# A change to a kernel

A Trainium2 kernel in raw Bass. Each change is traced through the code before it is run; then its result is given, and at the end why.

## The inputs

From the reference program:

~~~python
kernel_name = 'mk_perceiver_d1_seqx_r2_68bc5c'
~~~

The reference program's inputs, by name, type and shape:

~~~text
x: float32 [8, 64, 512]
ctx_1024: float32 [8, 1601, 512]
L0_xattn_W: float32 [512, 512]
L0_xattn_b: float32 [512]
L0_attn_wq: float32 [512, 1024]
L0_attn_wk: float32 [512, 1024]
L0_attn_wv: float32 [512, 1024]
L0_attn_wo: float32 [1024, 512]
L0_attn_proj: float32 [64, 64]
L0_attn_w1: float32 [512, 2048]
L0_attn_b1: float32 [2048]
L0_attn_w2: float32 [2048, 512]
L0_attn_b2: float32 [512]
L0_attn_g1: float32 [512]
L0_attn_beta1: float32 [512]
L0_attn_g2: float32 [512]
L0_attn_beta2: float32 [512]
L0_ffn_w_router: float32 [512, 8]
L0_ffn_w0: float32 [8, 512, 1024]
L0_ffn_w1: float32 [8, 512, 1024]
L0_ffn_wo: float32 [8, 1024, 512]
~~~

## The kernel

This version passes the check below. Parts that the changes do not touch are left out, as marked.

~~~python
import concourse.bass as bass
from concourse import mybir
from contextlib import ExitStack
def perceiver_block(nc, ins, out):
    f32, f32r = mybir.dt.float32, mybir.dt.float32r
    ACT = mybir.ActivationFunctionType
    ALU = mybir.AluOpType
    AX = mybir.AxisListType
    P = 128
    B, S, D = ins["x"].shape
    KEYS = ins["ctx_1024"].shape[1]
    NT = B * S // P
    KD = D // P
    CH = 4
    FULL = KEYS // P
    NC = FULL // CH + 1
    REM = KEYS - FULL * P
    REMP = REM + REM % 2
    NKT = FULL + 1
    assert FULL % CH == 0 and REM > 0
    EPS = 1e-5
    H, DH = 16, 64
    HD = H * DH
    FF = ins["L0_attn_w1"].shape[1]
    E, _, FE = ins["L0_ffn_w0"].shape
    OV = 7
    NB = E + OV
    RING = 3
# ... lines 29 to 32 left out
    with ExitStack() as ctx:
        def sb(name, shape, dt=f32, scope=ctx):
            return scope.enter_context(nc.sbuf_tensor(name, shape, dt))
        def sem(name):
            return ctx.enter_context(nc.semaphore(name))
        bank = [ctx.enter_context(nc.psum_tensor(f"bank{i}", [P, 512], f32)) for i in range(8)]
# ... lines 39 to 93 left out
        zeros = sb("zeros", [P, D])
        ones = sb("ones", [P, P])
        before = sb("before", [P, P])
# ... lines 97 to 101 left out
        x1n = sb("x1n", [P, NT, D], f32, layer)
# ... lines 103 to 109 left out
        proj2 = sb("proj2", [P, P], f32, late)
# ... lines 111 to 117 left out
        v1 = sb("v1", [P, NT, H, DH + 1], f32, late)
        at = [sb(f"at{i}", [P, 4, P], f32, late) for i in range(2)]
        oT_hi = sb("oT_hi", [P, HD // P, P], f32r, late)
        oT_lo = sb("oT_lo", [P, HD // P, P], f32r, late)
# ... lines 122 to 165 left out
        xs = nc.dram_tensor("slots_x", [(NB + 1) * P, D], f32).ap()
        ys = nc.dram_tensor("slots_y", [NB * P, D], f32).ap()
# ... lines 168 to 172 left out
        var_ready, rstd_ready, pn_ready = sem("var_ready"), sem("rstd_ready"), sem("pn_ready")
# ... lines 174 to 186 left out
        avT_hi_ready, avT_lo_ready, xo_done, x1_ready = sem("avT_hi_ready"), sem("avT_lo_ready"), sem("xo_done"), sem("x1_ready")
        stored = sem("stored")
        zeros_ready, slots_zeroed, router_loaded, index_ready, order_ready = sem("zeros_ready"), sem("slots_zeroed"), sem("router_loaded"), sem("index_ready"), sem("order_ready")
# ... lines 190 to 205 left out
        vec_loaded, vec2_loaded = sem("vec_loaded"), sem("vec2_loaded")
        proj_loaded, proj_zero, proj_hi_ready, proj_lo_ready, mask_ready = sem("proj_loaded"), sem("proj_zero"), sem("proj_hi_ready"), sem("proj_lo_ready"), sem("mask_ready")
# ... lines 208 to 210 left out
        v_done, v_ready, v_one = sem("v_done"), sem("v_ready"), sem("v_one")
        a_done, a_ready, o_done, o_ready = sem("a_done"), sem("a_ready"), sem("o_done"), sem("o_ready")
        oT_done, oT_hi_ready, oT_lo_ready = sem("oT_done"), sem("oT_hi_ready"), sem("oT_lo_ready")
        ao_done, xa_ready = sem("ao_done"), sem("xa_ready")
        up_done, gelu_ready, gl_hi_ready, gl_lo_ready, dn_done, x2_ready = sem("up_done"), sem("gelu_ready"), sem("gl_hi_ready"), sem("gl_lo_ready"), sem("dn_done"), sem("x2_ready")
        def unit(name, half, rows=False):
            w = ins[name].rearrange("(k p) n -> p k n", p=P)
            return w[:, KD * half:KD * (half + 1), :] if rows else w[:, :, 512 * half:512 * (half + 1)]
        UNITS = [unit(f"L0_attn_{n}", half) for n in ("wq", "wk", "wv") for half in range(2)]
# ... lines 220 to 222 left out
        NU = len(UNITS)
        USED = [(z_done, 4 * (u + 1)) for u in range(4)] + [(v_done, NT), (v_done, 2 * NT), (ao_done, NT), (ao_done, NT)]
        for i in range(FF // 512):
            USED += [(up_done, 4 * (i + 1)), (dn_done, 4 * (i + 1))]
        def upper(u):
            return w_hi_ready[u % RING], u // RING + 1
        def lower(u):
            return w_lo_ready[u % RING], u // RING + 1
        EU = 6
        POOL_UNITS = (4, 5)
        def expert_unit(e, j):
            w = ins["L0_ffn_" + ("w0", "w1", "w0", "w1", "wo", "wo")[j]]
            w = w[bass.ds(e, 1), :, :].rearrange("o (k p) n -> p (o k) n", p=P)
            return w[:, KD * (j - 4):KD * (j - 3), :] if j >= 4 else w[:, :, 512 * (j // 2):512 * (j // 2 + 1)]
        def turn_of(e, j):
            before = len(range(j, NU, RING)) if j < RING else 0
            return before + e + 1
        def expert_blocks(engine, e):
            most = NB - 1 if isinstance(e, int) else NB - 2
            return [engine.value_load(blocks[0:1, i, bass.ds(e, 1)], min_val=0, max_val=most) for i in range(2)]
        TB = [bank[0], bank[1], bank[2]]
        SB = [bank[3], bank[4]]
        PB = [bank[5], bank[6]]
        VB = bank[7]
        G = FULL + 1
        LO_STEPS = (2, 1, 1, 1)
        PT_SPLIT = [(0, 8), (8, NKT)]
        def groups(c):
            if c < NC - 1:
                return [(CH * c + k, [k]) for k in range(KD)]
            return [(G - 1, list(range(KD)))]
        def width(c):
            return CH * P if c < NC - 1 else REM
        def t_bank(g):
            return TB[g % len(TB)]
        def t_before(b, g):
            if g >= len(TB):
                return G * b + g - len(TB) + 1
            if isinstance(b, int) and b == 0:
                return None
            last = max(h for h in range(G) if h % len(TB) == g)
            return G * (b - 1) + last + 1
        block = ctx.enter_context(nc.Block())
        @block.sync
        def _(sp):
            sp.dma_start(xt[:, :, :], x_v).then_inc(x_loaded, 16)
            sp.dma_start(Wn[:, :, :], ins["L0_xattn_W"].rearrange("(k p) h -> p k h", p=P)).then_inc(W_loaded, 16)
            with nc.allow_non_contiguous_dma(reason="512 bias values, once"):
                sp.dma_start(b_col[:, :], ins["L0_xattn_b"].rearrange("(k p) -> p k", p=P)).then_inc(b_loaded, 16)
            def load_ctx(b, c):
                src = ins["ctx_1024"][b]
                if c < NC - 1:
                    src = src[0:FULL * P, :].rearrange("(p j) d -> p j d", j=FULL)[:, CH * c:CH * (c + 1), :]
                    dst = raw[b % 2][:, CH * c:CH * (c + 1), :]
                else:
                    src, dst = src[FULL * P:KEYS, :], raw[b % 2][0:REM, FULL, :]
                sp.dma_start(dst, src).then_inc(ctx_loaded[b % 2][c], 16)
# ... lines 280 to 290 left out
            sp.dma_start(b_bc[:, :], ins["L0_xattn_b"].partition_broadcast(P)).then_inc(b_loaded, 16)
            sp.wait_ge(x1_ready, NT)
            for name, dst in (("g1", gain), ("beta1", shift), ("b2", b2_bc)):
                sp.dma_start(dst[:, :], ins[f"L0_attn_{name}"].partition_broadcast(P)).then_inc(vec_loaded, 16)
            for u in range(NU):
                if u == 8:
                    sp.wait_ge(xT_lo_ready, KD)
                    for name, dst in (("g2", gain), ("beta2", shift)):
                        sp.dma_start(dst[:, :], ins[f"L0_attn_{name}"].partition_broadcast(P)).then_inc(vec2_loaded, 16)
                if u >= RING:
                    sp.wait_ge(*lower(u - RING))
                sp.dma_start(w_raw[u % RING][:, :, :], UNITS[u]).then_inc(w_loaded[u % RING], 16)
                if u == 0:
                    with nc.allow_non_contiguous_dma(reason="bias values by partition, once"):
                        sp.dma_start(b1_col[:, :], ins["L0_attn_b1"].rearrange("(f p) -> p f", p=P)).then_inc(b1_loaded, 16)
                    sp.wait_ge(proj_zero, 1)
                    for s in range(2):
                        sp.dma_start(proj2[DH * s:DH * (s + 1), DH * s:DH * (s + 1)], ins["L0_attn_proj"]).then_inc(proj_loaded, 16)
            sp.dma_start(w_router[:, :, :], ins["L0_ffn_w_router"].rearrange("(k p) e -> p k e", p=P)).then_inc(router_loaded, 16)
            sp.wait_ge(zeros_ready, 1)
            sp.dma_start(xs.rearrange("(n p) d -> p n d", p=P), zeros[:, :].unsqueeze(1).to_broadcast([P, NB + 1, D])).then_inc(slots_zeroed, 16)
            sp.dma_start(ys[E * P:NB * P, :].rearrange("(n p) d -> p n d", p=P), zeros[:, :].unsqueeze(1).to_broadcast([P, OV, D])).then_inc(slots_zeroed, 16)
            def load_expert(e):
                for j in range(EU):
                    if not (isinstance(e, int) and j >= RING):
                        sp.wait_ge(e_lo_ready[j], turn_of(e, j) - 1)
                    sp.dma_start(e_raw[j][:, :, :], expert_unit(e, j)).then_inc(e_loaded[j], 16)
                    if isinstance(e, int) and j == RING - 1:
                        sp.wait_ge(x2_ready, NT)
# ... lines 320 to 322 left out
            sp.wait_ge(xo_ready, NT)
            sp.dma_start(out_v, xt[:, :, :]).then_inc(stored, 16)
            sp.wait_ge(stored, 16)
        @block.gpsimd
        def _(pool):
            steps = [0]
            def link(ins_):
                steps[0] += 1
                ins_.then_inc(pool_step, 1)
                pool.wait_ge(pool_step, steps[0])
# ... lines 333 to 336 left out
            pool.wait_ge(var_ready, 1)
            nc.gpsimd.tensor_tensor(rstd[:, :], rstd[:, :], mhalf[:, :], ALU.pow).then_inc(rstd_ready, 1)
            def take_pw(b, par):
                if not (isinstance(b, int) and b < 2):
                    pool.wait_ge(qk_done, NC * (b - 1))
                nc.gpsimd.tensor_copy(pw[par][:, :, :], pw_all[:, :, bass.ds(b, 1), :].rearrange("p k o m -> p k (o m)").bitcast(f32))\
                    .then_inc(pw_ready, 1)
            def split_ctx(b, par, c):
                first, last = CH * c, min(CH * (c + 1), NKT)
                pool.wait_ge(nat_hi_ready, NKT * b + last)
                nc.gpsimd.tensor_tensor(nat_lo[:, first:last, :], raw[par][:, first:last, :],
                                        nat_hi[:, first:last, :].bitcast(f32), ALU.subtract).then_inc(nat_lo_ready[c], 1)
            def stage(b, par, queries=True, following=True):
                split_ctx(b, par, 2)
                split_ctx(b, par, 3)
                if queries:
                    take_pw(b + 2, par)
                if following:
                    split_ctx(b + 1, 1 - par, 1)
# ... lines 356 to 361 left out
            with pool.Fori(0, B // 2 - 2) as i:
                stage(2 * i + 1, 1)
                stage(2 * i + 2, 0)
            stage(B - 3, 1)
            stage(B - 2, 0, queries=False)
            stage(B - 1, 1, queries=False, following=False)
            def root(count, t):
                pool.wait_ge(var_ready, count)
                nc.gpsimd.tensor_tensor(rstd[:, t:t + 1], rstd[:, t:t + 1], mhalf[:, t:t + 1], ALU.pow).then_inc(rstd_ready, 1)
            for t in range(NT):
                root(2 * t + 2, t)
                root(2 * t + 3, t)
            pool.wait_ge(x1_ready, NT)
            link(nc.gpsimd.memset(mask[:, :], 1.0))
            link(nc.gpsimd.affine_select(out=mask[:, :], in_=mask[:, :], compare_op=ALU.is_ge, fill=0.0, base=0,
                                         pattern=[[1, P]], channel_multiplier=-1))
            nc.gpsimd.affine_select(out=mask[:, S:P], in_=mask[:, S:P], compare_op=ALU.is_ge, fill=0.0, base=-S,
                                    pattern=[[0, P - S]], channel_multiplier=1).then_inc(mask_ready, 1)
            nc.gpsimd.iota(e_int[:, :], pattern=[[1, E]], base=0, channel_multiplier=0).then_inc(index_ready, 1)
            link(nc.gpsimd.memset(ones[:, :], 1.0))
            nc.gpsimd.affine_select(out=before[:, :], in_=ones[:, :], compare_op=ALU.is_gt, fill=0.0, base=0,
# ... lines 383 to 387 left out
            pool.wait_ge(var_ready, 3 * NT + 2)
            nc.gpsimd.tensor_tensor(rstd[:, :], rstd[:, :], mhalf[:, :], ALU.pow).then_inc(rstd_ready, 1)
            def split_w(e, j):
                pool.wait_ge(e_hi_ready[j], turn_of(e, j))
                nc.gpsimd.tensor_tensor(e_lo[j][:, :, :], e_raw[j][:, :, :], e_hi[j][:, :, :].bitcast(f32),
                                        ALU.subtract).then_inc(e_lo_ready[j], 1)
# ... lines 394 to 410 left out
        def _(act):
# ... lines 412 to 436 left out
            def low_scores(b, c):
                act.wait_ge(qk_done, NC * b + c + 1)
                if not (isinstance(b, int) and b == 0 and c < 2):
                    act.wait_ge(s_ready, NC * b + c - 1)
                nc.scalar.activation(sc_low[c % 2][:, 0:width(c)], SB[c % 2][S:2 * S, 0:width(c)], ACT.Copy).then_inc(s_low, 1)
            def take_av(b):
                act.wait_ge(avt_done, b + 1)
                nc.scalar.activation(avT[:, :, bass.ds(S * b, S)], VB[:, 0:KD * S].rearrange("p (k s) -> p k s", k=KD),
                                     ACT.Copy).then_inc(avt_ready, 1)
            def prob_parts(b):
                for h, (t0, t1) in enumerate(PT_SPLIT):
                    act.wait_ge(pt_done, 2 * b + h + 1)
                    if not (isinstance(b, int) and b == 0):
                        act.wait_ge(pv_done, NC * b)
                    nc.scalar.activation(pT[:, t0:t1, 0:S], PB[h][:, 0:(t1 - t0) * S].rearrange("p (j s) -> p j s", s=S),
                                         ACT.Copy).then_inc(pt_hi, 1)
            def exps(b, par):
                act.wait_ge(max_ready, b + 1)
                if not (isinstance(b, int) and b < 2):
                    act.wait_ge(rinv_ready, b - 1)
                nc.scalar.activation(sc[par][0:S, 0:KEYS], sc[par][0:S, 0:KEYS], ACT.Exp, bias=nbias[par][:, :],
                                     accum_out=rsum[par][:, :]).then_inc(exp_done, 1)
            def split_tiles(b, par, tiles):
                for j in tiles:
                    if j % CH == 0:
                        c = j // CH
                        act.wait_ge(ctx_loaded[par][c], 16 * (b // 2 + 1) if isinstance(b, int) else 16 * ((b - par) // 2 + 1))
                        if not (isinstance(b, int) and b == 0):
                            act.wait_ge(pv_done, NC * (b - 1) + c + 1)
                    nc.scalar.activation(nat_hi[:, j, :], raw[par][:, j, :], ACT.Copy).then_inc(nat_hi_ready, 1)
            def take_low_values(b):
                act.wait_ge(pv_done, NC * (b + 1))
                nc.scalar.activation(pv_low[:, :], VB[S:2 * S, :], ACT.Copy).then_inc(pv_low_ready, 1)
            def scale_values(b):
                act.wait_ge(rinv_ready, b + 1)
                act.wait_ge(av_sum, b + 1)
                nc.scalar.activation(av[0:S, :], pv_low[:, :], ACT.Copy, scale=rinv[:, :]).then_inc(av_ready, 1)
            def stage(b, par, scores=True, values=True, earlier=True, ahead=True):
                n, npar = b + 1, 1 - par
                def tiles(*js):
                    if values:
                        split_tiles(b, par, js)
# ... lines 479 to 528 left out
            nc.scalar.activation(avT_hi[:, :, :], avT[:, :, :], ACT.Copy).then_inc(avT_hi_ready, 1)
            def split_w(u):
                act.wait_ge(w_loaded[u % RING], 16 * (u // RING + 1))
                if u >= RING:
                    act.wait_ge(*USED[u - RING])
                nc.scalar.activation(w_hi[u % RING][:, :, :], w_raw[u % RING][:, :, :], ACT.Copy).then_inc(w_hi_ready[u % RING], 1)
            def upper_xT(n):
                for k in range(KD):
                    act.wait_ge(xT_done, KD * n + k + 1)
                    nc.scalar.activation(xT_hi[:, k, :], bank[k][:, :], ACT.Copy).then_inc(xT_hi_ready, 1)
            act.wait_ge(proj_loaded, 32)
            nc.scalar.activation(proj2_hi[:, :], proj2[:, :], ACT.Copy).then_inc(proj_hi_ready, 1)
            split_w(0)
            upper_xT(0)
            split_w(1)
            split_w(2)
            def upper_z(n):
                act.wait_ge(z_done, n + 1)
                if n >= 2:
                    act.wait_ge(f_done, n - 1)
                nc.scalar.activation(z_hi[n % 2][:, :], bank[n % 2][:, :], ACT.Copy).then_inc(z_hi_ready, 1)
            def exp_neg(n):
                act.wait_ge(neg_ready, n + 1)
                nc.scalar.activation(neg[n % 2][:, :], neg[n % 2][:, :], ACT.Exp).then_inc(e_ready, 1)
# ... lines 553 to 566 left out
            for t in range(NT):
                for half in range(2):
                    act.wait_ge(oT_done, 2 * t + half + 1)
                    if t >= 1:
                        act.wait_ge(ao_done, t)
                    nc.scalar.activation(oT_hi[:, 4 * half:4 * (half + 1), :], bank[4 + half][:, :].rearrange("p (k n) -> p k n", n=P),
                                         ACT.Copy).then_inc(oT_hi_ready, 1)
# ... lines 574 to 588 left out
            def split_e(e, j, wait):
                act.wait_ge(e_loaded[j], 16 * turn_of(e, j))
                act.wait_ge(*wait)
                nc.scalar.activation(e_hi[j][:, :, :], e_raw[j][:, :, :], ACT.Copy).then_inc(e_hi_ready[j], 1)
# ... lines 593 to 601 left out
            def load_rows(b):
                nc.scalar.dma_start(xg[:, :], xs[bass.ds(b * P, P), :]).then_inc(xg_loaded, 16)
            def upper_rows(b):
                act.wait_ge(xgT_done, b + 1)
                nc.scalar.activation(xgT_hi[:, :, :], bank[7][:, :].rearrange("p (k n) -> p k n", n=P), ACT.Copy).then_inc(xgT_hi_ready, 1)
            def silu(b, half):
                act.wait_ge(unit_done[2 * half], b + 1)
                nc.scalar.activation(sg[half][:, :], bank[2 * half][:, :], ACT.Silu).then_inc(silu_ready, 1)
            def upper_hidden(b, half):
                act.wait_ge(hmT_done, 2 * b + half + 1)
                nc.scalar.activation(hmT_hi[half][:, :, :], bank[4 + half][:, :].rearrange("p (k n) -> p k n", n=P),
                                     ACT.Copy).then_inc(hmT_hi_ready, 1)
            def expert_block(b, e, again=False, last=False):
                def split(j):
                    if not again and not last:
                        split_e(e + 1, j, (unit_done[j], b + 1))
# ... lines 618 to 633 left out
                act.wait_ge(y_ready, b + 2)
                nc.scalar.dma_start(ys[bass.ds(b * P, P), :], yb[:, :]).then_inc(last_y_stored if last else y_stored, 16)
            act.wait_ge(slots_ready, 4)
            act.wait_ge(scattered, 16 * 2 * NT)
# ... lines 638 to 652 left out
        def _(dve):
            steps = [0]
            def link(ins_):
                steps[0] += 1
                ins_.then_inc(dve_step, 1)
                dve.wait_ge(dve_step, steps[0])
# ... lines 659 to 667 left out
            link(last)
            nc.vector.tensor_scalar(rstd[:, :], mv[:, :, 1], EPS, None, ALU.add).then_inc(var_ready, 1)
            dve.wait_ge(rstd_ready, 1)
            for t in range(NT):
                nc.vector.tensor_scalar(pn[:, t, :], xt[:, t, :], mv[:, t, 0:1], rstd[:, t:t + 1],
# ... lines 673 to 683 left out
            def evacuate(b, c, between=()):
                for (g, ks), after in zip(groups(c), tuple(between) + (None,) * KD):
                    dve.wait_ge(t_hi, G * b + g + 1)
                    n = width(c) if len(ks) == 1 else REMP
                    nc.vector.tensor_tensor(ct_lo[c % 2][:, ks[0]:ks[-1] + 1, 0:n],
                                            t_bank(g)[:, :].rearrange("p (k n) -> p k n", k=len(ks))[:, :, 0:n],
                                            ct_hi[c % 2][:, ks[0]:ks[-1] + 1, 0:n].bitcast(f32), ALU.subtract).then_inc(t_lo, 1)
                    if after:
                        after()
            def add_scores(b, par, c):
                dve.wait_ge(s_low, NC * b + c + 1)
                if c == 0 and not (isinstance(b, int) and b < 2):
                    dve.wait_ge(pt_done, 2 * (b - 1))
                nc.vector.tensor_tensor(sc[par][0:S, 512 * c:512 * c + width(c)], SB[c % 2][0:S, 0:width(c)],
                                        sc_low[c % 2][:, 0:width(c)], ALU.add).then_inc(s_ready, 1)
            def chunk_max(b, par, c):
                dve.wait_ge(s_ready, NC * b + c + 1)
                return nc.vector.reduce_max(mx4[:, c:c + 1], sc[par][0:S, 512 * c:512 * c + width(c)], AX.X)
            def split_half(b, par, half):
                first, last = CH // 2 * half, CH // 2 * (half + 1)
                dve.wait_ge(nat_hi_ready, NKT * b + last)
                nc.vector.tensor_tensor(nat_lo[:, first:last, :], raw[par][:, first:last, :],
                                        nat_hi[:, first:last, :].bitcast(f32), ALU.subtract).then_inc(nat_lo_ready[0], 1)
            def step_to(ins_, n):
                ins_.then_inc(dve_step, 1)
                dve.wait_ge(dve_step, n)
            base = steps[0]
            def max_stage(b, par):
                n = base + 3 * b
                step_to(chunk_max(b, par, 3), n + 1)
                step_to(nc.vector.reduce_max(mx[:, 0:1], mx4[:, :], AX.X), n + 2)
                step_to(nc.vector.tensor_tensor(mx[:, 1:2], mx[:, 0:1], pb[:, bass.ds(b, 1)], ALU.add), n + 3)
                if not (isinstance(b, int) and b < 2):
                    dve.wait_ge(exp_done, b - 1)
                nc.vector.tensor_tensor(nbias[par][:, :], pb[:, bass.ds(b, 1)], mx[:, 1:2], ALU.subtract).then_inc(max_ready, 1)
            def prob_parts(b):
                for h, (t0, t1) in enumerate(PT_SPLIT):
                    dve.wait_ge(pt_hi, 2 * b + h + 1)
                    nc.vector.tensor_tensor(pT[:, t0:t1, S:2 * S], PB[h][:, 0:(t1 - t0) * S].rearrange("p (j s) -> p j s", s=S),
                                            pT[:, t0:t1, 0:S].bitcast(f32), ALU.subtract).then_inc(pt_lo, 1)
            def sum_values(b):
                dve.wait_ge(pv_low_ready, b + 1)
                nc.vector.tensor_tensor(pv_low[:, :], VB[0:S, :], pv_low[:, :], ALU.add).then_inc(av_sum, 1)
            def stage(b, par, scores=True, values=True, earlier=True, ahead=True):
                n, npar = b + 1, 1 - par
                if earlier:
# ... lines 730 to 772 left out
            def residual(t):
                dve.wait_ge(xo_done, t + 1)
                link(nc.vector.tensor_tensor(xo[:, t, :], bank[t][:, :], b_bc[:, :], ALU.add))
                nc.vector.scalar_tensor_tensor(xt[:, t, :], xo[:, t, :], 0.0, xt[:, t, :], ALU.max, ALU.add).then_inc(x1_ready, 1)
            def tile_stats(src, t):
                link(nc.vector.bn_stats(stats[:, t, :], src[:, t, :]))
                link(nc.vector.bn_aggr(mv[:, t, :], stats[:, t, :]))
                nc.vector.tensor_scalar(rstd[:, t:t + 1], mv[:, t, 1:2], EPS, None, ALU.add).then_inc(var_ready, 1)
            def normalise(dst, src, t):
                return nc.vector.tensor_scalar(dst[:, t, :], src[:, t, :], mv[:, t, 0:1], rstd[:, t:t + 1], ALU.subtract, ALU.mult)
            def gained(src, t, count):
                dve.wait_ge(rstd_ready, count)
                link(nc.vector.scalar_tensor_tensor(xn[:, t, :], src[:, t, :], mv[:, t, 0:1], gain[:, :], ALU.subtract, ALU.mult))
                nc.vector.scalar_tensor_tensor(xn[:, t, :], xn[:, t, :], rstd[:, t:t + 1], shift[:, :], ALU.mult, ALU.add).then_inc(xn_ready, 1)
            for t in range(NT):
                residual(t)
                if t == NT - 1:
                    dve.wait_ge(x1_ready, NT)
                    nc.vector.memset(zeros[:, :], 0.0).then_inc(zeros_ready, 1)
                    nc.vector.memset(proj2[:, :], 0.0).then_inc(proj_zero, 1)
                    nc.vector.memset(v1[:, :, :, DH:DH + 1], 1.0).then_inc(v_one, 1)
                dve.wait_ge(x1_ready, t + 1)
            for t in range(NT):
                tile_stats(xt, t)
                if t >= 1:
                    gained(x1n, t - 1, 2 * t + 1)
                dve.wait_ge(rstd_ready, 2 * t + 2)
                link(normalise(x1n, xt, t))
                tile_stats(x1n, t)
                if t == 0:
                    dve.wait_ge(vec_loaded, 48)
            gained(x1n, NT - 1, 2 * NT + 1)
            def split_w(u):
                dve.wait_ge(*upper(u))
                if u >= RING:
                    dve.wait_ge(*USED[u - RING])
                nc.vector.tensor_tensor(w_lo[u % RING][:, :, :], w_raw[u % RING][:, :, :], w_hi[u % RING][:, :, :].bitcast(f32),
                                        ALU.subtract).then_inc(w_lo_ready[u % RING], 1)
            def lower_xT(n):
                for k in range(KD):
                    dve.wait_ge(xT_hi_ready, KD * n + k + 1)
                    nc.vector.tensor_tensor(xT_lo[:, k, :], bank[k][:, :], xT_hi[:, k, :].bitcast(f32), ALU.subtract).then_inc(xT_lo_ready, 1)
            dve.wait_ge(proj_hi_ready, 1)
            nc.vector.tensor_tensor(proj2_lo[:, :], proj2[:, :], proj2_hi[:, :].bitcast(f32), ALU.subtract).then_inc(proj_lo_ready, 1)
            split_w(0)
            lower_xT(0)
            split_w(1)
            split_w(2)
            def lower_z(n):
                dve.wait_ge(z_hi_ready, n + 1)
                nc.vector.tensor_tensor(z_lo[n % 2][:, :], bank[n % 2][:, :], z_hi[n % 2][:, :].bitcast(f32), ALU.subtract).then_inc(z_lo_ready, 1)
            def negative(n):
                dve.wait_ge(f_done, n + 1)
                nc.vector.tensor_scalar(neg[n % 2][:, :], bank[2 + n % 2][:, :], 0.0, None, ALU.min).then_inc(neg_ready, 1)
            def feature(n):
                dve.wait_ge(e_ready, n + 1)
                nc.vector.scalar_tensor_tensor(phi[n // 8][:, n % 8, :], bank[2 + n % 2][:, :], 0.0, neg[n % 2][:, :],
                                               ALU.max, ALU.add).then_inc(phi_ready, 1)
            for n in range(H):
                lower_z(n)
# ... lines 833 to 840 left out
            for u in range(2):
                dve.wait_ge(v_ready, NT * (u + 1))
                split_w(6 + u)
            dve.wait_ge(mask_ready, 1)
            NG = 4 * NT
            def masked(n):
                dve.wait_ge(a_done, n + 1)
                if n >= 2:
                    dve.wait_ge(o_done, n - 1)
                nc.vector.tensor_tensor(at[n % 2][:, :, :], bank[n % 4][:, :].rearrange("p (h q) -> p h q", h=4),
                                        mask[:, :].unsqueeze(1).to_broadcast([P, 4, P]), ALU.mult).then_inc(a_ready, 1)
            def divided(n):
                t, g, s = n // 4, n // 2 % 2, n % 2
                o = bank[6 + n % 2][:, 0:4 * (DH + 1)].rearrange("p (h d) -> p h d", d=DH + 1)
                dve.wait_ge(o_done, n + 1)
                link(nc.vector.tensor_scalar(den[:, 0, :], o[:, :, DH], 1e-6, None, ALU.add))
                link(nc.vector.reciprocal(den[:, 1, :], den[:, 0, :]))
                if n % 4 == 0 and t >= 2:
                    dve.wait_ge(oT_done, 2 * (t - 1))
                dst = heads[:, t % 2, :].rearrange("p (m s d) -> p m s d", s=2, d=DH)[:, 4 * g:4 * (g + 1), s, :]
                nc.vector.tensor_tensor(dst, o[:, :, 0:DH], den[:, 1, :].unsqueeze(2).to_broadcast([P, 4, DH]), ALU.mult).then_inc(o_ready, 1)
            def lower_oT(t):
                for half in range(2):
                    dve.wait_ge(oT_hi_ready, 2 * t + half + 1)
                    nc.vector.tensor_tensor(oT_lo[:, 4 * half:4 * (half + 1), :], bank[4 + half][:, :].rearrange("p (k n) -> p k n", n=P),
                                            oT_hi[:, 4 * half:4 * (half + 1), :].bitcast(f32), ALU.subtract).then_inc(oT_lo_ready, 1)
            def attended(t):
                dve.wait_ge(ao_done, t + 1)
                nc.vector.tensor_tensor(x1n[:, t, :], x1n[:, t, :], bank[6 + t % 2][:, :], ALU.add).then_inc(xa_ready, 1)
            for t in range(NT):
                for n in range(4 * t, 4 * t + 4):
                    masked(n)
                    if n % 4 >= 1:
                        divided(n - 1)
                divided(4 * t + 3)
                lower_oT(t)
                if t == 0:
                    split_w(8)
                if t == NT - 1:
                    dve.wait_ge(oT_done, 2 * NT)
                    gained(x1n, 2, 2 * NT + 4)
                attended(t)
                dve.wait_ge(xa_ready, t + 1)
                tile_stats(x1n, t)
                if t == NT - 2:
                    dve.wait_ge(vec2_loaded, 32)
                    dve.wait_ge(oT_done, 2 * (NT - 1))
                    gained(x1n, 0, 2 * NT + 2)
                    gained(x1n, 1, 2 * NT + 3)
            gained(x1n, NT - 1, 2 * NT + 5)
            lower_xT(1)
            split_w(9)
            split_w(10)
            for n in range(FF // P):
                dve.wait_ge(gelu_ready, n + 1)
                if n >= 2:
                    dve.wait_ge(dn_done, n - 1)
                nc.vector.tensor_copy(gl_hi[n % 2][:, :], gl[n % 2][:, :]).then_inc(gl_hi_ready, 1)
# ... lines 899 to 911 left out
            for t in range(NT):
                nc.vector.tensor_tensor(xt[:, t, :], xt[:, t, :], bank[4 + t][:, :], ALU.add).then_inc(x2_ready, 1)
            dve.wait_ge(x2_ready, NT)
            for t in range(NT):
# ... lines 916 to 919 left out
            link(last)
            nc.vector.tensor_scalar(rstd[:, :], mv[:, :, 1], EPS, None, ALU.add).then_inc(var_ready, 1)
            dve.wait_ge(rstd_ready, 3 * NT + 2)
            for t in range(NT):
                normalise(xn, xt, t).then_inc(xn_ready, 1)
            dve.wait_ge(index_ready, 1)
            link(nc.vector.tensor_copy(e_idx[:, :], e_int[:, :]))
# ... lines 927 to 929 left out
            def over_tokens(a):
                return a.unsqueeze(1).to_broadcast([P, NT, E])
            def over_experts(a):
                return a.unsqueeze(2).to_broadcast([P, NT, E])
            def split_e(e, j):
                if j not in POOL_UNITS:
                    dve.wait_ge(e_hi_ready[j], turn_of(e, j))
                    nc.vector.tensor_tensor(e_lo[j][:, :, :], e_raw[j][:, :, :], e_hi[j][:, :, :].bitcast(f32),
                                            ALU.subtract).then_inc(e_lo_ready[j], 1)
# ... lines 939 to 942 left out
            for k in range(2):
# ... lines 944 to 948 left out
                if k == 0:
                    link(nc.vector.scalar_tensor_tensor(logits[:, :, :], pick[0][:, :, :], -3e38, logits[:, :, :], ALU.mult, ALU.add))
            nc.vector.tensor_tensor(chosen[:, :, :], pick[0][:, :, :], pick[1][:, :, :], ALU.add).then_inc(chosen_ready, 1)
            nc.vector.tensor_tensor(gap[:, :], best[1][:, :], best[0][:, :], ALU.subtract).then_inc(gap_ready, 1)
            split_e(0, 3)
# ... lines 954 to 975 left out
            def lower_rows(b):
                dve.wait_ge(xgT_hi_ready, b + 1)
                nc.vector.tensor_tensor(xgT_lo[:, :, :], bank[7][:, :].rearrange("p (k n) -> p k n", n=P), xgT_hi[:, :, :].bitcast(f32),
                                        ALU.subtract).then_inc(xgT_lo_ready, 1)
            def hidden(b, half):
                dve.wait_ge(silu_ready, 2 * b + half + 1)
                dve.wait_ge(unit_done[2 * half + 1], b + 1)
                nc.vector.tensor_tensor(hm[half][:, :], bank[2 * half + 1][:, :], sg[half][:, :], ALU.mult).then_inc(hm_ready, 1)
            def lower_hidden(b, half):
                dve.wait_ge(hmT_hi_ready, 2 * b + half + 1)
                nc.vector.tensor_tensor(hmT_lo[half][:, :, :], bank[4 + half][:, :].rearrange("p (k n) -> p k n", n=P),
                                        hmT_hi[half][:, :, :].bitcast(f32), ALU.subtract).then_inc(hmT_lo_ready, 1)
            def expert_block(b, e, again=False, last=False):
                def split(j):
                    if not again and not last:
                        split_e(e + 1, j)
# ... lines 992 to 1022 left out
        def _(pe):
            def product(dst, left, right, first=True, last=True):
                n = len(left)
                for k, ((lh, ll), (rh, rl)) in enumerate(zip(left, right)):
                    nc.tensor.matmul(dst, lh, rh, start=first and k == 0, stop=False)
                    nc.tensor.matmul(dst, lh, rl, start=False, stop=False)
                    mm = nc.tensor.matmul(dst, ll, rh, start=False, stop=last and k == n - 1)
                return mm
            def turn(dst, src, waited):
                if waited:
                    return nc.tensor.matmul(dst, src, ident[0:S, 0:S], start=True, stop=True)
                return nc.tensor.transpose(dst, src, ident[0:S, 0:S])
# ... lines 1035 to 1052 left out
            pe.wait_ge(pb_ready, 1)
            def transposes(b, par, c, some=slice(None)):
                pe.wait_ge(ctx_loaded[par][c], 16 * (b // 2 + 1) if isinstance(b, int) else 16 * ((b - par) // 2 + 1))
                tiles = range(CH * c, min(CH * (c + 1), NKT))
                for g, ks in groups(c)[some]:
# ... lines 1058 to 1067 left out
            def scores(b, par, c):
                g_last = groups(c)[-1][0]
                pe.wait_ge(t_lo, G * b + g_last + 1)
                if c >= 2:
                    pe.wait_ge(s_ready, NC * b + c - 1)
                elif not (isinstance(b, int) and b == 0):
                    pe.wait_ge(s_ready, NC * (b - 1) + NC - 2 + c + 1)
                n = width(c) if c < NC - 1 else REMP
                for k in range(KD):
                    nc.tensor.matmul(SB[c % 2][:, 0:n], pw[par][:, k, :], ct_hi[c % 2][:, k, 0:n], start=k == 0, stop=False)
                    mm = nc.tensor.matmul(SB[c % 2][:, 0:n], pw[par][:, k, :], ct_lo[c % 2][:, k, 0:n], start=False, stop=k == KD - 1)
                mm.then_inc(qk_done, 1)
            def av_transposes(b):
                pe.wait_ge(av_ready, b + 1)
                for k in range(KD):
                    mm = turn(VB[:, k * S:(k + 1) * S], av[:, k * P:(k + 1) * P], k == 0)
                mm.then_inc(avt_done, 1)
            def prob_transposes(b, par):
                pe.wait_ge(exp_done, b + 1)
                for h, (t0, t1) in enumerate(PT_SPLIT):
                    if not (isinstance(b, int) and b == 0):
                        pe.wait_ge(pt_lo, 2 * (b - 1) + h + 1)
                    for j in range(t0, t1):
                        mm = turn(PB[h][:, (j - t0) * S:(j - t0 + 1) * S], sc[par][:, j * P:(j + 1) * P], j == t0)
                    mm.then_inc(pt_done, 1)
            def values_of(b, c):
                if c == 0 and not (isinstance(b, int) and b == 0):
                    pe.wait_ge(avt_ready, b)
                for h, (t0, t1) in enumerate(PT_SPLIT):
                    if CH * c == t0:
                        pe.wait_ge(pt_lo, 2 * b + h + 1)
                pe.wait_ge(nat_lo_ready[c], LO_STEPS[c] * (b + 1))
                for j in range(CH * c, min(CH * (c + 1), NKT)):
                    nc.tensor.matmul(VB[:, :], pT[:, j, :], nat_hi[:, j, :], start=j == 0, stop=False)
                    mm = nc.tensor.matmul(VB[:, :], pT[:, j, :], nat_lo[:, j, :], start=False, stop=j == NKT - 1)
                mm.then_inc(pv_done, 1)
            def stage(b, par, scores_too=True, values=True, earlier=True, ahead=True):
                n, npar = b + 1, 1 - par
                if values:
# ... lines 1107 to 1153 left out
            def parts(u):
                return w_hi[u % RING], w_lo[u % RING]
            def transpose_xn(n):
                for t in range(NT):
                    pe.wait_ge(xn_ready, NT * n + t + 1)
                    for k in range(KD):
                        mm = nc.tensor.transpose(bank[k][:, t * P:(t + 1) * P], xn[:, t, k * P:(k + 1) * P], ident[:, :])
                        if t == NT - 1:
                            mm.then_inc(xT_done, 1)
                pe.wait_ge(xT_lo_ready, KD * (n + 1))
            xT = [(xT_hi[:, k, :], xT_lo[:, k, :]) for k in range(KD)]
            def columns(u, m):
                hi, lo = parts(u)
                return [(hi[:, k, m * P:(m + 1) * P], lo[:, k, m * P:(m + 1) * P]) for k in range(KD)]
            def rows(u):
                hi, lo = parts(u)
                return [(hi[:, k, :], lo[:, k, :]) for k in range(KD)]
            pe.wait_ge(x1_ready, NT)
            transpose_xn(0)
            def features(n):
                pe.wait_ge(z_lo_ready, n + 1)
                if n >= 2:
                    pe.wait_ge(phi_ready, n - 1)
                product(bank[2 + n % 2][:, :], [(proj2_hi[:, :], proj2_lo[:, :])], [(z_hi[n % 2][:, :], z_lo[n % 2][:, :])]).then_inc(f_done, 1)
            pe.wait_ge(proj_lo_ready, 1)
            for n in range(H):
                u = n // 4
                if n % 4 == 0:
                    pe.wait_ge(*lower(u))
                if n >= 2:
                    pe.wait_ge(z_lo_ready, n - 1)
                product(bank[n % 2][:, :], columns(u, n % 4), xT).then_inc(z_done, 1)
                if n >= 1:
                    features(n - 1)
            features(H - 1)
            for u in range(2):
                pe.wait_ge(*lower(4 + u))
                for t in range(NT):
                    n = NT * u + t
                    if n >= 2:
                        pe.wait_ge(v_ready, n - 1)
                    product(bank[4 + n % 2][:, :], [(hi[:, t * P:(t + 1) * P], lo[:, t * P:(t + 1) * P]) for hi, lo in xT],
                            rows(4 + u)).then_inc(v_done, 1)
            pe.wait_ge(v_ready, 2 * NT)
            pe.wait_ge(v_one, 1)
            pe.wait_ge(phi_ready, H)
            def weights(n):
                t, g, s = n // 4, n // 2 % 2, n % 2
                if n >= 4:
                    pe.wait_ge(a_ready, n - 3)
                half = slice(DH * s, DH * (s + 1))
                for m in range(4):
                    k, q = (phi[i][half, 4 * g + m, t * P:(t + 1) * P] for i in (1, 0))
                    mm = nc.tensor.matmul(bank[n % 4][:, m * P:(m + 1) * P], k, q, start=True, stop=True)
                mm.then_inc(a_done, 1)
            def weighted(n):
                t, g, s = n // 4, n // 2 % 2, n % 2
                pe.wait_ge(a_ready, n + 1)
                if n >= 2:
                    pe.wait_ge(o_ready, n - 1)
                if t and n % 4 < 2:
                    pe.wait_ge(xa_ready, t)
                for m in range(4):
                    head = 2 * (4 * g + m) + s
                    mm = nc.tensor.matmul(bank[6 + n % 2][:, m * (DH + 1):(m + 1) * (DH + 1)], at[n % 2][:, m, :], v1[:, t, head, :],
                                          start=True, stop=True)
                mm.then_inc(o_done, 1)
            for t in range(NT):
                for n in range(4 * t, 4 * t + 4):
                    weights(n)
                    if n % 4 >= 1:
                        weighted(n - 1)
                weighted(4 * t + 3)
                pe.wait_ge(o_ready, 4 * t + 4)
                for half in range(2):
                    if t >= 1:
                        pe.wait_ge(oT_lo_ready, 2 * t - 1 + half)
                    for k in range(4):
                        at_ = (4 * half + k) * P
                        mm = nc.tensor.transpose(bank[4 + half][:, k * P:(k + 1) * P], heads[:, t % 2, at_:at_ + P], ident[:, :])
                    mm.then_inc(oT_done, 1)
                pe.wait_ge(oT_lo_ready, 2 * t + 2)
                pe.wait_ge(*lower(6))
                pe.wait_ge(*lower(7))
                product(bank[6 + t % 2][:, :], [(oT_hi[:, k, :], oT_lo[:, k, :]) for k in range(HD // P)],
                        rows(6) + rows(7)).then_inc(ao_done, 1)
            transpose_xn(1)
            def down(n):
                if n % 4 == 0:
                    pe.wait_ge(*lower(9 + 2 * (n // 4)))
                hi, lo = parts(9 + 2 * (n // 4))
                pe.wait_ge(gl_lo_ready, n + 1)
                for t in range(NT):
                    left = (gl_hi[n % 2][:, t * P:(t + 1) * P], gl_lo[n % 2][:, t * P:(t + 1) * P])
                    mm = product(bank[4 + t][:, :], [left], [(hi[:, n % 4, :], lo[:, n % 4, :])], n == 0, n == FF // P - 1)
                mm.then_inc(dn_done, 1)
            for n in range(FF // P):
                u = 8 + 2 * (n // 4)
                if n % 4 == 0:
                    pe.wait_ge(*lower(u))
                if n >= 2:
                    pe.wait_ge(gelu_ready, n - 1)
                product(bank[n % 2][:, :], columns(u, n % 4), xT).then_inc(up_done, 1)
                if n >= 1:
                    down(n - 1)
# ... lines 1259 to 1279 left out
            def rows_transposed(b):
                pe.wait_ge(xg_loaded, 16 * (b + 1))
                for k in range(KD):
                    mm = nc.tensor.transpose(bank[7][:, k * P:(k + 1) * P], xg[:, k * P:(k + 1) * P], ident[:, :])
                mm.then_inc(xgT_done, 1)
            def unit_rows(j):
                return [(e_hi[j][:, k, :], e_lo[j][:, k, :]) for k in range(KD)]
            def up(e, j):
                pe.wait_ge(e_lo_ready[j], turn_of(e, j))
                product(bank[j][:, :], [(xgT_hi[:, k, :], xgT_lo[:, k, :]) for k in range(KD)], unit_rows(j)).then_inc(unit_done[j], 1)
            def hidden_transposed(b, half):
                pe.wait_ge(hm_ready, 2 * b + half + 1)
                for k in range(4):
                    mm = nc.tensor.transpose(bank[4 + half][:, k * P:(k + 1) * P], hm[half][:, k * P:(k + 1) * P], ident[:, :])
                mm.then_inc(hmT_done, 1)
            def down_half(b, e, half):
                pe.wait_ge(e_lo_ready[4 + half], turn_of(e, 4 + half))
                pe.wait_ge(hmT_lo_ready, 2 * b + half + 1)
                product(bank[6][:, :], [(hmT_hi[half][:, k, :], hmT_lo[half][:, k, :]) for k in range(4)], unit_rows(4 + half),
                        half == 0, half == 1).then_inc(unit_done[4 + half], 1)
# ... lines 1300 to 1328 left out
def kernel(**inputs):
# ... lines 1330 to 1335 left out
    for name in inputs:
        a = _np.ascontiguousarray(inputs[name])
        arrays[f"in_{name}_dram"] = a
        args[name] = nc.dram_tensor(f"in_{name}_dram", a.shape, _mybir.dt.from_np(a.dtype), kind="ExternalInput").ap()
    out = nc.dram_tensor("out_0_dram", inputs["x"].shape, _mybir.dt.float32, kind="ExternalOutput").ap()
# ... lines 1341 to 1344 left out
~~~

## The check

Each version is built for the chip and then run in the instruction-level simulator with its race detector on. The run must end, and the outputs must be finite and agree with the reference within bounds. A version can fail by a data race, a semaphore race, a deadlock, NaN or inf, wrong values, a read of memory that it has not written, or a refusal by the build. The simulator fills memory that was never written with NaN and refuses most reads of bytes that still belong to an earlier tile.

## Change 1, to the kernel above

~~~diff
--- before.py
+++ after.py
@@ -368,9 +368,9 @@
             def root(count, t):
                 pool.wait_ge(var_ready, count)
                 nc.gpsimd.tensor_tensor(rstd[:, t:t + 1], rstd[:, t:t + 1], mhalf[:, t:t + 1], ALU.pow).then_inc(rstd_ready, 1)
-            for t in range(NT):
-                root(2 * t + 2, t)
-                root(2 * t + 3, t)
+            for n in range(2):
+                for t in range(NT):
+                    root(2 + n * NT + t, t)
             pool.wait_ge(x1_ready, NT)
             link(nc.gpsimd.memset(mask[:, :], 1.0))
             link(nc.gpsimd.affine_select(out=mask[:, :], in_=mask[:, :], compare_op=ALU.is_ge, fill=0.0, base=0,
@@ -536,9 +536,9 @@
                 for k in range(KD):
                     act.wait_ge(xT_done, KD * n + k + 1)
                     nc.scalar.activation(xT_hi[:, k, :], bank[k][:, :], ACT.Copy).then_inc(xT_hi_ready, 1)
+            split_w(0)
             act.wait_ge(proj_loaded, 32)
             nc.scalar.activation(proj2_hi[:, :], proj2[:, :], ACT.Copy).then_inc(proj_hi_ready, 1)
-            split_w(0)
             upper_xT(0)
             split_w(1)
             split_w(2)
@@ -786,21 +786,17 @@
                 nc.vector.scalar_tensor_tensor(xn[:, t, :], xn[:, t, :], rstd[:, t:t + 1], shift[:, :], ALU.mult, ALU.add).then_inc(xn_ready, 1)
             for t in range(NT):
                 residual(t)
-                if t == NT - 1:
-                    dve.wait_ge(x1_ready, NT)
-                    nc.vector.memset(zeros[:, :], 0.0).then_inc(zeros_ready, 1)
-                    nc.vector.memset(proj2[:, :], 0.0).then_inc(proj_zero, 1)
-                    nc.vector.memset(v1[:, :, :, DH:DH + 1], 1.0).then_inc(v_one, 1)
                 dve.wait_ge(x1_ready, t + 1)
-            for t in range(NT):
                 tile_stats(xt, t)
-                if t >= 1:
-                    gained(x1n, t - 1, 2 * t + 1)
-                dve.wait_ge(rstd_ready, 2 * t + 2)
+            nc.vector.memset(proj2[:, :], 0.0).then_inc(proj_zero, 1)
+            for t in range(NT):
+                dve.wait_ge(rstd_ready, 2 + t)
                 link(normalise(x1n, xt, t))
                 tile_stats(x1n, t)
                 if t == 0:
                     dve.wait_ge(vec_loaded, 48)
+                else:
+                    gained(x1n, t - 1, NT + 1 + t)
             gained(x1n, NT - 1, 2 * NT + 1)
             def split_w(u):
                 dve.wait_ge(*upper(u))
@@ -817,6 +813,8 @@
             split_w(0)
             lower_xT(0)
             split_w(1)
+            nc.vector.memset(zeros[:, :], 0.0).then_inc(zeros_ready, 1)
+            nc.vector.memset(v1[:, :, :, DH:DH + 1], 1.0).then_inc(v_one, 1)
             split_w(2)
             def lower_z(n):
                 dve.wait_ge(z_hi_ready, n + 1)
@@ -847,7 +845,7 @@
                 dve.wait_ge(a_done, n + 1)
                 if n >= 2:
                     dve.wait_ge(o_done, n - 1)
-                nc.vector.tensor_tensor(at[n % 2][:, :, :], bank[n % 4][:, :].rearrange("p (h q) -> p h q", h=4),
+                nc.vector.tensor_tensor(at[n % 2][:, :, :], bank[n % 3][:, :].rearrange("p (h q) -> p h q", h=4),
                                         mask[:, :].unsqueeze(1).to_broadcast([P, 4, P]), ALU.mult).then_inc(a_ready, 1)
             def divided(n):
                 t, g, s = n // 4, n // 2 % 2, n % 2
@@ -866,27 +864,29 @@
                                             oT_hi[:, 4 * half:4 * (half + 1), :].bitcast(f32), ALU.subtract).then_inc(oT_lo_ready, 1)
             def attended(t):
                 dve.wait_ge(ao_done, t + 1)
-                nc.vector.tensor_tensor(x1n[:, t, :], x1n[:, t, :], bank[6 + t % 2][:, :], ALU.add).then_inc(xa_ready, 1)
+                nc.vector.tensor_tensor(x1n[:, t, :], x1n[:, t, :], bank[3][:, :], ALU.add).then_inc(xa_ready, 1)
             for t in range(NT):
                 for n in range(4 * t, 4 * t + 4):
                     masked(n)
                     if n % 4 >= 1:
                         divided(n - 1)
+                    elif t >= 1:
+                        lower_oT(t - 1)
+                        if t == 1:
+                            split_w(8)
                 divided(4 * t + 3)
-                lower_oT(t)
-                if t == 0:
-                    split_w(8)
-                if t == NT - 1:
-                    dve.wait_ge(oT_done, 2 * NT)
-                    gained(x1n, 2, 2 * NT + 4)
-                attended(t)
-                dve.wait_ge(xa_ready, t + 1)
-                tile_stats(x1n, t)
-                if t == NT - 2:
-                    dve.wait_ge(vec2_loaded, 32)
-                    dve.wait_ge(oT_done, 2 * (NT - 1))
-                    gained(x1n, 0, 2 * NT + 2)
-                    gained(x1n, 1, 2 * NT + 3)
+                if t >= 1:
+                    attended(t - 1)
+                    dve.wait_ge(xa_ready, t)
+                    tile_stats(x1n, t - 1)
+            lower_oT(NT - 1)
+            dve.wait_ge(vec2_loaded, 32)
+            dve.wait_ge(oT_done, 2 * NT)
+            for t in range(NT - 1):
+                gained(x1n, t, 2 * NT + 2 + t)
+            attended(NT - 1)
+            dve.wait_ge(xa_ready, NT)
+            tile_stats(x1n, NT - 1)
             gained(x1n, NT - 1, 2 * NT + 5)
             lower_xT(1)
             split_w(9)
@@ -1199,31 +1199,24 @@
             pe.wait_ge(phi_ready, H)
             def weights(n):
                 t, g, s = n // 4, n // 2 % 2, n % 2
-                if n >= 4:
-                    pe.wait_ge(a_ready, n - 3)
+                if n >= 3:
+                    pe.wait_ge(a_ready, n - 2)
                 half = slice(DH * s, DH * (s + 1))
                 for m in range(4):
                     k, q = (phi[i][half, 4 * g + m, t * P:(t + 1) * P] for i in (1, 0))
-                    mm = nc.tensor.matmul(bank[n % 4][:, m * P:(m + 1) * P], k, q, start=True, stop=True)
+                    mm = nc.tensor.matmul(bank[n % 3][:, m * P:(m + 1) * P], k, q, start=True, stop=True)
                 mm.then_inc(a_done, 1)
             def weighted(n):
                 t, g, s = n // 4, n // 2 % 2, n % 2
                 pe.wait_ge(a_ready, n + 1)
                 if n >= 2:
                     pe.wait_ge(o_ready, n - 1)
-                if t and n % 4 < 2:
-                    pe.wait_ge(xa_ready, t)
                 for m in range(4):
                     head = 2 * (4 * g + m) + s
                     mm = nc.tensor.matmul(bank[6 + n % 2][:, m * (DH + 1):(m + 1) * (DH + 1)], at[n % 2][:, m, :], v1[:, t, head, :],
                                           start=True, stop=True)
                 mm.then_inc(o_done, 1)
-            for t in range(NT):
-                for n in range(4 * t, 4 * t + 4):
-                    weights(n)
-                    if n % 4 >= 1:
-                        weighted(n - 1)
-                weighted(4 * t + 3)
+            def heads_transposed(t):
                 pe.wait_ge(o_ready, 4 * t + 4)
                 for half in range(2):
                     if t >= 1:
@@ -1232,11 +1225,33 @@
                         at_ = (4 * half + k) * P
                         mm = nc.tensor.transpose(bank[4 + half][:, k * P:(k + 1) * P], heads[:, t % 2, at_:at_ + P], ident[:, :])
                     mm.then_inc(oT_done, 1)
-                pe.wait_ge(oT_lo_ready, 2 * t + 2)
-                pe.wait_ge(*lower(6))
-                pe.wait_ge(*lower(7))
-                product(bank[6 + t % 2][:, :], [(oT_hi[:, k, :], oT_lo[:, k, :]) for k in range(HD // P)],
-                        rows(6) + rows(7)).then_inc(ao_done, 1)
+            def projected(t, part):
+                if part == 0:
+                    pe.wait_ge(oT_lo_ready, 2 * t + 2)
+                    pe.wait_ge(*lower(6))
+                    pe.wait_ge(*lower(7))
+                    if t >= 1:
+                        pe.wait_ge(xa_ready, t)
+                some = slice(2 * part, 2 * part + 2)
+                mm = product(bank[3][:, :], [(oT_hi[:, k, :], oT_lo[:, k, :]) for k in range(HD // P)][some],
+                             (rows(6) + rows(7))[some], part == 0, part == 3)
+                if part == 3:
+                    mm.then_inc(ao_done, 1)
+            for t in range(NT):
+                weights(4 * t)
+                if t >= 1:
+                    heads_transposed(t - 1)
+                weights(4 * t + 1)
+                for i in range(4):
+                    weighted(4 * t + i)
+                    if t >= 1:
+                        projected(t - 1, i)
+                    if i < 2:
+                        weights(4 * t + i + 2)
+            heads_transposed(NT - 1)
+            for part in range(4):
+                projected(NT - 1, part)
+            pe.wait_ge(xa_ready, NT)
             transpose_xn(1)
             def down(n):
                 if n % 4 == 0:
~~~

### Trace

1. The hunks in order.
 - Pool `root` loop: `rstd` columns, `var_ready`, `rstd_ready`, first all `xt` tiles and then all `x1n` tiles.
 - ACT: `split_w(0)` moves ahead of the `proj_loaded` wait.
 - DVE: `tile_stats(xt, t)` joins the residual loop, and the memset of `proj2` follows that loop. `gained` gets new counts.
 - DVE: the memsets of `zeros` and `v1` move after `split_w(1)`.
 - `masked` reads `bank[n % 3]`.
 - `attended` reads `bank[3]`. `lower_oT`, `split_w(8)`, `attended` and `tile_stats` run one tile later, and the `gained` calls regroup.
 - PE: `weights` uses three banks. The `xa_ready` wait leaves `weighted`. Transposes and the projection, now four parts in bank 3, are interleaved. A final `xa_ready` wait is added.

2. Sizes. `USED`, `bank[4 + t]`, the removed calls for tiles 0, 1 and 2 and the kept ones for NT-1 agree with NT = 4. `xo[:, t, :]` written from `bank[t]` gives D = 512 and KD = 4. There are 16 head groups n.

3. Statistics counts. `var_ready` stands at 1 after the pn statistics. The four `tile_stats(xt, t)` bring 2..5 and the four on `x1n` bring 6..9. Pool waits `2 + n * NT + t`: 2..5, then 6..9, each for column t. DVE waits `rstd_ready, 2 + t` before `normalise`: 2, 3, 4, 5. `gained(x1n, t - 1, NT + 1 + t)` waits 6, 7, 8 for tiles 0, 1, 2, and the last waits 9. Each count names its own column.

4. Does a DVE write of `rstd` or `mv` meet an unfinished access? `tile_stats(x1n, t)` follows `link(normalise(...))`, so the reads have completed. The Pool write of that column is covered by `rstd_ready >= 2 + t`. The next Pool write waits for `var_ready >= 6 + t`. Inside `tile_stats`, both producers are linked. `bn_stats` on `xt` follows `dve.wait_ge(x1_ready, t + 1)`, which covers the same-engine read-after-write that the Trainium skill's Vector page warns about. The declarations of `stats` and `mv` are left out, so whether their earlier use now matters to an overlaid buffer is not guessed at.

5. The `proj2` memset still lies behind the completion of every residual: the loop's last trip waits `x1_ready, 4`. SP loads unit 0 before it waits for `proj_zero`, so ACT's early `split_w(0)` needs only `w_loaded[0] >= 16`. It precedes no producer that SP or DVE needs for that load. DVE then gets `proj_hi_ready`, followed by `w_hi_ready`. No cycle forms.

6. Could `zeros_ready` or `v_one` come too late? SP waits for `zeros_ready` only after the whole unit loop, and nothing before the memset needs that point. PE waits for `v_one` before the first `weights`. The column `DH:DH + 1` is apart from the value columns 0..63, and PE waits separately for `v_ready, 8`. `vec_loaded, 48` is awaited at t = 0, before the first `gained` at t = 1.

7. Score banks. `weights(3)` reuses bank 0 and waits `a_ready, 1`, which is `masked(0)`. `weights(7)` reuses bank 1 and waits 5, from `masked(4)`. `weights(15)` reuses bank 0 and waits 13, from `masked(12)`. `masked(n)` waits `a_done, n + 1`. On entry, banks 2 and 3 are free by `phi_ready, H`. That also places z's readers of banks 0 and 1 earlier. `at[n % 2]` is guarded by `o_done, n - 1`.

8. Bank 3 and the sums. `projected(t, part)` slices 0:2, 2:4, 4:6, 6:8 of eight pairs. `start` is true only at part 0's first matmul and `stop` only at part 3's last. Between parts PE writes banks 0, 1, 2, 6 and 7. The PSUM page says `first_mm` clears only its own 2 KiB bank in the written quadrants, so no partial sum loses its bits. `projected(1, 0)` waits `xa_ready, 1`, and `attended(t)` waits `ao_done, t + 1`, so reads and writes of bank 3 alternate. With the projection gone from banks 6 and 7, the remaining wait `o_ready, n - 1` is the correct guard for `weighted`.

9. Deadlock run, t = 0. PE issues weights 0, 1, weighted 0, weights 2, weighted 1, weights 3, weighted 2, 3. DVE runs masked 0, 1, divided 0, masked 2, divided 1, masked 3, divided 2, 3. Every wait points back.
 t = 1: `weights(4)` needs `a_ready` 2. `heads_transposed(0)` needs `o_ready` 4. DVE does `masked(4)`, then `lower_oT(0)` after ACT's copy, then `split_w(8)`. PE's `weights(5)` does not wait for that, and `weighted(4)` needs `a_ready` 5, already given. `projected(0, 0)` needs `oT_lo_ready` 2. `masked(6)` needs `weights(6)`, which sits behind that part and is released by `lower_oT(0)` earlier in the DVE queue. `attended(0)` comes after `divided(7)`, and PE issues `projected(0, 3)` without needing it.

10. Is ACT part of a cycle at t = 2 or 3? The oT copy for tile t waits `ao_done, t`. `heads_transposed(1)` is in PE trip 2, after `projected(0, 3)` of trip 1 gave `ao_done` 1. For the last tile, `ao_done` 3 comes from trip 3. `split_w(8)` on ACT lies in lines left out. The printed waits for it are `v_done, 8` and the SP load, both already satisfiable.

11. `oT_hi` is overwritten only after `ao_done, t`, and the increment is on the last matmul of part 3. The TensorE page states matmuls complete in program order, so all parts have read. `oT_lo` follows `oT_hi_ready`. Banks 4 and 5 are guarded by `oT_lo_ready, 2 * t - 1 + half`: 1 and 2 at t = 1, 5 and 6 at t = 3. `heads[:, t % 2]` at t = 2 waits `oT_done` 2, the end of tile 0's transposes.

12. Tail. The old waits on `oT_done` before `gained` hint that `heads` may share bytes with `xn`; the declaration is left out. The new code waits `oT_done, 8` before any `gained`, at least as strong. Statistics counts go 10..13, and `gained` waits 10, 11, 12 and then 13. The Pool lines serving them are left out, but DVE raises the counts in the same tile order. `attended(3)` needs `ao_done` 4, and `projected(3, 0)` needs `xa_ready` 3, given before.

13. `transpose_xn(1)` writes banks 0..3. `weighted(15)` waited `a_ready, 16`, which frees 0..2, and `pe.wait_ge(xa_ready, NT)` frees bank 3 even before `xn_ready` 5 could let PE in. `down` finds banks 4 and 5 free by `oT_lo_ready, 8`, and banks 6 and 7 by `o_ready, 16`.

14. Weighing: no fault is found in the printed lines. The riskiest new access is `transpose_xn(1)` writing `bank[3]` beside `attended(3)`, closed by `pe.wait_ge(xa_ready, NT)`. The split projection group is closed by `first` and `last`. Residual doubt lies in the omitted Pool and ACT lines and the overlays. The forecast is that the version passes.

Verdict before the run: it passes the check (chance of passing: 90 in 100).

### Result

The version passed the check.

## Why change 1 passed

A near version failed with a data race:

~~~text
PsumBankConflict: PSUM bank conflict (core 0): DVE READ(bank3) and the earlier PE WRITE(bank3) both use PSUM bank 3, partitions 0-31, and nothing orders them: the earlier instruction is PE instruction #1796 and engine DVE is only synchronized with PE instructions through #1784.
Prior Instruction I-5063 :  PE Matmult out=[dt.float32@bank3_set+256:[[512, 128], [1, 128]]] in=[dt.float32@ident_set:[[128, 128], [1, 128]], dt.float32@xn_set+1408:[[2048, 128], [1, 128]]] start_tensor_calc=True stop_tensor_calc=True is_transpose=True tile_size=(128, 128) tile_position=(0, 0) 
[cut]
~~~

From that version to this one:

~~~diff
--- before.py
+++ after.py
@@ -1252,4 +1252,5 @@
             for part in range(4):
                 projected(NT - 1, part)
+            pe.wait_ge(xa_ready, NT)
             transpose_xn(1)
             def down(n):
~~~

The easiest place to break is the hand-over of `bank[3]` from the last projection to `transpose_xn(1)`. DVE now issues `gained(x1n, t, 2 * NT + 2 + t)` for tiles 0 to 2 before `attended(NT - 1)`. These raise `xn_ready` to 5, 6 and 7, which is what the transposes of tiles 0 to 2 wait for. `attended(NT - 1)` reads `bank[3]` only afterwards, while the k = 3 transposes write that bank. The line `pe.wait_ge(xa_ready, NT)` holds PE until that read has completed.

The near version lacks only this line. Its message names a PE transpose into bank 3 from `xn_set+1408`, which is 2 * 512 + 3 * 128, so tile 2 and k = 3, at column 256. That is the last tile admitted without `attended(3)`. The DVE read is likely `attended(NT - 1)`; the message does not print that instruction. The code gives no order for the pair, and the PSUM page says two engines on one bank and quadrant at once raise a hardware error.

Before the change, `attended` read `bank[6 + t % 2]`, which the transposes do not touch.

The four-part sum is sound: `first` is true only at part 0, `last` only at part 3, and no other group uses bank 3 between parts.

The trace in hindsight. The forecast was right. Step 13 decided it, and step 14 named the right access and line. Step 13 is false where it says the wait "frees bank 3 even before `xn_ready` 5 could let PE in". `xn_ready` reaches 7 before `attended(3)` is issued, so `xa_ready` 4 comes later than `xn_ready` 5, and the added wait is the line that holds PE.

Steps 4, 10 and 12 touched left-out declarations and the Pool and ACT lines. The pass settles for the checker that these give no race or deadlock there. Whether `heads` and `xn` share bytes stays unshown.

To carry over. When a PSUM result moves to a bank that a later phase writes, check that the later phase's own wait comes after the last read of that bank. Here `xn_ready` for three tiles was raised before that read, and in this kernel a wait on the reader's own semaphore closes the gap.
